# Finer-grained handoffs in the attention phase: per-bank QKV evacuation and reordered probability-times-value passes

A Trainium2 kernel in raw Bass, reviewed for correctness before it was run.

## The reference

~~~python
import numpy as np
import jax
import jax.numpy as jnp
def _softmax(x, axis=-1):
    return jax.nn.softmax(x, axis=axis)
def _gelu(x):
    return jax.nn.gelu(x, approximate=True)
def _silu(x):
    return jax.nn.silu(x)
def _sigmoid(x):
    return jax.nn.sigmoid(x)
def _layernorm(x, axis=-1, eps=1e-05):
    m = jnp.mean(x, axis=axis, keepdims=True)
    v = jnp.var(x, axis=axis, keepdims=True)
    return (x - m) / jnp.sqrt(v + eps)
def _scatter_add(tgt, idx, src, axis=0):
    return tgt.at[idx].add(src)
def _segment_sum(src, seg, n):
    return jax.ops.segment_sum(src, seg, n)
kernel_name = 'mk_adaln_attn_ffn_d1_seqx_r4_3b4c06'
def setup_inputs(seed: int=0):
    np.random.seed(seed)
    _w = jnp.asarray
    def _rec_inputs():
        import jax
        import jax.numpy as jnp
        _rk = jax.random.key(seed)
        x = -0.000125 + 0.9999 * jax.random.normal(jax.random.fold_in(_rk, 1), (32, 64, 1024), jnp.float32)
        _lenS = 64 - jax.random.randint(jax.random.fold_in(_rk, 7), (32,), 0, max(1, 64 // 4) + 1, jnp.int32)
        _lenS2 = 64 - jax.random.randint(jax.random.fold_in(_rk, 8), (32,), 0, max(1, 64 // 4) + 1, jnp.int32)
        itok_B_0_2 = jax.random.randint(jax.random.fold_in(_rk, 11), (32,), 0, 3, jnp.int32)
        itok_B_0_7 = jax.random.randint(jax.random.fold_in(_rk, 12), (32,), 0, 8, jnp.int32)
        return (x, itok_B_0_2, itok_B_0_7)
    x, itok_B_0_2, itok_B_0_7 = _rec_inputs()
    def _L0_cond_setup():
        import jax, jax.numpy as jnp
        import numpy as np
        B, S, D_IN, D_OUT = (4, 512, 1024, 1024)
        R, NUM_LABELERS = (32, 5)
        LORA_SCALING = 16 / 32
        key = jax.random.key(seed)
        k1, k2, k3, k4, k5 = jax.random.split(key, 5)
        x = jax.random.normal(k1, (B, S, D_IN), dtype=jnp.float32)
        labeler_index = jax.random.randint(k2, (B,), 0, NUM_LABELERS, dtype=jnp.int64)
        W = jax.random.normal(k3, (D_OUT, D_IN), dtype=jnp.float32) * 0.02
        lora_A = jax.random.normal(k4, (NUM_LABELERS, D_IN, R), dtype=jnp.float32) * 0.02
        lora_B_w = jax.random.normal(k5, (D_OUT, R), dtype=jnp.float32) * 0.02
        return {'x': x, 'labeler_index': labeler_index, 'W': W, 'lora_A': lora_A, 'lora_B_w': lora_B_w}
    _L0_cond_all = _L0_cond_setup()
    _L0_cond_in = {k: v for k, v in _L0_cond_all.items() if k in ('W', 'lora_A', 'lora_B_w')}
    del _L0_cond_all
    def _L0_attn_setup():
        import jax, jax.numpy as jnp
        import numpy as np
        import math
        D_MODEL = 1024
        NUM_HEADS = 32
        NUM_KV_HEADS = 8
        HEAD_DIM = D_MODEL // NUM_HEADS
        GROUP = NUM_HEADS // NUM_KV_HEADS
        SEQ_LEN = 512
        BATCH = 2
        ROPE_THETA = 10000.0
        def apply_rope(x, start_pos=0):
            b, h, s, hd = x.shape
            inv_freq = 1.0 / ROPE_THETA ** (jnp.arange(0, hd, 2, dtype=jnp.float32) / hd)
            pos = jnp.arange(start_pos, start_pos + s, dtype=jnp.float32)
            ang = pos[:, None] * inv_freq[None, :]
            cos = jnp.cos(ang).astype(x.dtype)
            sin = jnp.sin(ang).astype(x.dtype)
            xr = x[..., 0::2]
            xi = x[..., 1::2]
            out_r = xr * cos - xi * sin
            out_i = xr * sin + xi * cos
            return jnp.stack([out_r, out_i], axis=-1).reshape(b, h, s, hd)
        key = jax.random.key(seed)
        ks = jax.random.split(key, 5)
        qkv_dim = HEAD_DIM * (NUM_HEADS + 2 * NUM_KV_HEADS)
        scale = 1.0 / math.sqrt(D_MODEL)
        return {'x': jax.random.normal(ks[0], (BATCH, SEQ_LEN, D_MODEL), jnp.float32), 'w_qkv': jax.random.normal(ks[1], (qkv_dim, D_MODEL), jnp.float32) * scale, 'b_qkv': jax.random.normal(ks[2], (qkv_dim,), jnp.float32) * 0.01, 'w_o': jax.random.normal(ks[3], (D_MODEL, D_MODEL), jnp.float32) * scale, 'b_o': jax.random.normal(ks[4], (D_MODEL,), jnp.float32) * 0.01}
    _L0_attn_all = _L0_attn_setup()
    _L0_attn_in = {k: v for k, v in _L0_attn_all.items() if k in ('w_qkv', 'b_qkv', 'w_o', 'b_o')}
    del _L0_attn_all
    def _L0_cond2_setup():
        import jax, jax.numpy as jnp
        import numpy as np
        TOP_K = 2
        LANG_BIAS = 5.0
        SCALING = 32.0 / 16.0
        LANGUAGE_PAD_ID = -1
        key = jax.random.key(seed)
        ks = jax.random.split(key, 6)
        B, T, D, O, E, R = (4, 512, 1024, 1024, 8, 16)
        x = jax.random.normal(ks[0], (B, T, D), dtype=jnp.float32)
        language_ids = jax.random.randint(ks[1], (B,), 0, E).astype(jnp.int64)
        W = jax.random.normal(ks[2], (O, D), dtype=jnp.float32) * (1.0 / np.sqrt(D))
        Wr = jax.random.normal(ks[3], (E, D), dtype=jnp.float32) * (1.0 / np.sqrt(D))
        A = jax.random.normal(ks[4], (E, R, D), dtype=jnp.float32) * (1.0 / np.sqrt(D))
        Bm = jax.random.normal(ks[5], (O, R), dtype=jnp.float32) * 0.0
        Bm = jnp.broadcast_to(Bm, (E, O, R)) + jax.random.normal(ks[5], (E, O, R), dtype=jnp.float32) * 0.02
        return {'x': x, 'language_ids': language_ids, 'W': W, 'Wr': Wr, 'A': A, 'B': Bm}
    _L0_cond2_all = _L0_cond2_setup()
    _L0_cond2_in = {k: v for k, v in _L0_cond2_all.items() if k in ('W', 'Wr', 'A', 'B')}
    del _L0_cond2_all
    def _L0_ffn_setup():
        import jax, jax.numpy as jnp
        import numpy as np
        R = 16
        NUM_EXPERTS = 8
        TOP_K = 2
        LORA_ALPHA = 32
        SCALING = LORA_ALPHA / R
        key = jax.random.key(seed)
        ks = jax.random.split(key, 6)
        d_in, d_out = (1024, 1024)
        x = jax.random.normal(ks[0], (4, 512, d_in), dtype=jnp.float32)
        W_base = jax.random.normal(ks[1], (d_out, d_in), dtype=jnp.float32) * 0.02
        b_base = jax.random.normal(ks[2], (d_out,), dtype=jnp.float32) * 0.02
        W_router = jax.random.normal(ks[3], (NUM_EXPERTS, d_in), dtype=jnp.float32) * 0.01
        A = jax.random.normal(ks[4], (NUM_EXPERTS, R, d_in), dtype=jnp.float32) * 0.02
        B = jax.random.normal(ks[5], (NUM_EXPERTS, d_out, R), dtype=jnp.float32) * 0.02
        return {'x': x, 'W_base': W_base, 'b_base': b_base, 'W_router': W_router, 'A': A, 'B': B}
    _L0_ffn_all = _L0_ffn_setup()
    _L0_ffn_in = {k: v for k, v in _L0_ffn_all.items() if k in ('W_base', 'b_base', 'W_router', 'A', 'B')}
    del _L0_ffn_all
    return {'x': x, 'itok_B_0_2': itok_B_0_2, 'itok_B_0_7': itok_B_0_7, 'L0_cond_W': _L0_cond_in['W'], 'L0_cond_lora_A': _L0_cond_in['lora_A'], 'L0_cond_lora_B_w': _L0_cond_in['lora_B_w'], 'L0_attn_w_qkv': _L0_attn_in['w_qkv'], 'L0_attn_b_qkv': _L0_attn_in['b_qkv'], 'L0_attn_w_o': _L0_attn_in['w_o'], 'L0_attn_b_o': _L0_attn_in['b_o'], 'L0_cond2_W': _L0_cond2_in['W'], 'L0_cond2_Wr': _L0_cond2_in['Wr'], 'L0_cond2_A': _L0_cond2_in['A'], 'L0_cond2_B': _L0_cond2_in['B'], 'L0_ffn_W_base': _L0_ffn_in['W_base'], 'L0_ffn_b_base': _L0_ffn_in['b_base'], 'L0_ffn_W_router': _L0_ffn_in['W_router'], 'L0_ffn_A': _L0_ffn_in['A'], 'L0_ffn_B': _L0_ffn_in['B']}
def reference(x, itok_B_0_2, itok_B_0_7, L0_cond_W, L0_cond_lora_A, L0_cond_lora_B_w, L0_attn_w_qkv, L0_attn_b_qkv, L0_attn_w_o, L0_attn_b_o, L0_cond2_W, L0_cond2_Wr, L0_cond2_A, L0_cond2_B, L0_ffn_W_base, L0_ffn_b_base, L0_ffn_W_router, L0_ffn_A, L0_ffn_B):
    import jax
    import jax.numpy as jnp
    def _L0_cond_ref(x, labeler_index, W, lora_A, lora_B_w):
        import jax, jax.numpy as jnp
        import numpy as np
        B, S, D_IN, D_OUT = (4, 512, 1024, 1024)
        R, NUM_LABELERS = (32, 5)
        LORA_SCALING = 16 / 32
        base = jnp.einsum('bsi,oi->bso', x, W)
        labelers_A = lora_A[labeler_index]
        low = jnp.einsum('bsi,bir->bsr', x, labelers_A)
        delta = jnp.einsum('bsr,or->bso', low, lora_B_w) * LORA_SCALING
        return base + delta
    def _L0_attn_ref(x, w_qkv, b_qkv, w_o, b_o):
        import jax, jax.numpy as jnp
        import numpy as np
        import math
        D_MODEL = 1024
        NUM_HEADS = 32
        NUM_KV_HEADS = 8
        HEAD_DIM = D_MODEL // NUM_HEADS
        GROUP = NUM_HEADS // NUM_KV_HEADS
        SEQ_LEN = 512
        BATCH = 2
        ROPE_THETA = 10000.0
        def apply_rope(x, start_pos=0):
            b, h, s, hd = x.shape
            inv_freq = 1.0 / ROPE_THETA ** (jnp.arange(0, hd, 2, dtype=jnp.float32) / hd)
            pos = jnp.arange(start_pos, start_pos + s, dtype=jnp.float32)
            ang = pos[:, None] * inv_freq[None, :]
            cos = jnp.cos(ang).astype(x.dtype)
            sin = jnp.sin(ang).astype(x.dtype)
            xr = x[..., 0::2]
            xi = x[..., 1::2]
            out_r = xr * cos - xi * sin
            out_i = xr * sin + xi * cos
            return jnp.stack([out_r, out_i], axis=-1).reshape(b, h, s, hd)
        bs, seq_len, d_model = x.shape
        qkv = x @ w_qkv.T + b_qkv
        q_dim = NUM_HEADS * HEAD_DIM
        kv_dim = NUM_KV_HEADS * HEAD_DIM
        q, k, v = jnp.split(qkv, [q_dim, q_dim + kv_dim], axis=-1)
        q = q.reshape(bs, seq_len, NUM_HEADS, HEAD_DIM).transpose(0, 2, 1, 3)
        k = k.reshape(bs, seq_len, NUM_KV_HEADS, HEAD_DIM).transpose(0, 2, 1, 3)
        v = v.reshape(bs, seq_len, NUM_KV_HEADS, HEAD_DIM).transpose(0, 2, 1, 3)
        q = apply_rope(q, 0)
        k = apply_rope(k, 0)
        k = jnp.repeat(k, GROUP, axis=1)
        v = jnp.repeat(v, GROUP, axis=1)
        scores = jnp.einsum('bhqd,bhkd->bhqk', q, k) / math.sqrt(HEAD_DIM)
        causal = jnp.tril(jnp.ones((seq_len, seq_len), dtype=bool))
        scores = jnp.where(causal[None, None, :, :], scores, jnp.float32(-1e+20))
        attn = jax.nn.softmax(scores, axis=-1)
        out = jnp.einsum('bhqk,bhkd->bhqd', attn, v)
        out = out.transpose(0, 2, 1, 3).reshape(bs, seq_len, d_model)
        return out @ w_o.T + b_o
    def _L0_cond2_ref(x, language_ids, W, Wr, A, B):
        import jax, jax.numpy as jnp
        import numpy as np
        TOP_K = 2
        LANG_BIAS = 5.0
        SCALING = 32.0 / 16.0
        LANGUAGE_PAD_ID = -1
        base = jnp.einsum('btd,od->bto', x, W)
        E = Wr.shape[0]
        logits = jnp.einsum('btd,ed->bte', x.astype(jnp.float32), Wr.astype(jnp.float32))
        expert_targets = language_ids
        valid = expert_targets >= 0
        tgt = jnp.where(valid, expert_targets, 0)
        bias = jax.nn.one_hot(tgt, E, dtype=logits.dtype) * LANG_BIAS
        bias = jnp.where(valid[:, None], bias, 0.0)
        logits = logits + bias[:, None, :]
        topw, topi = jax.lax.top_k(logits, TOP_K)
        weights = jax.nn.softmax(topw, axis=-1)
        gates = jnp.sum(jax.nn.one_hot(topi, E, dtype=weights.dtype) * weights[..., None], axis=-2)
        gates = gates.astype(x.dtype)
        h = jnp.einsum('btd,erd->bter', x, A)
        lora_out = jnp.einsum('bter,bte,eor->bto', h, gates, B)
        return base + SCALING * lora_out
    def _L0_ffn_ref(x, W_base, b_base, W_router, A, B):
        import jax, jax.numpy as jnp
        import numpy as np
        R = 16
        NUM_EXPERTS = 8
        TOP_K = 2
        LORA_ALPHA = 32
        SCALING = LORA_ALPHA / R
        orig_shape = x.shape
        d_in = x.shape[-1]
        x_flat = x.reshape(-1, d_in)
        logits = x_flat @ W_router.T
        probs = jax.nn.softmax(logits, axis=-1)
        topk_probs, topk_idx = jax.lax.top_k(probs, TOP_K)
        topk_probs = topk_probs / jnp.sum(topk_probs, axis=-1, keepdims=True)
        onehot = jax.nn.one_hot(topk_idx, NUM_EXPERTS, dtype=x.dtype)
        combine = jnp.einsum('nk,nke->ne', topk_probs, onehot)
        h = jnp.einsum('nd,erd->ner', x_flat, A)
        hw = h * combine[:, :, None]
        expert_out = jnp.einsum('ner,eor->no', hw, B) * SCALING
        base_out = x_flat @ W_base.T + b_base
        out = base_out + expert_out
        return out.reshape(*orig_shape[:-1], W_base.shape[0])
    x = x + _L0_attn_ref(_L0_cond_ref(x, itok_B_0_2, L0_cond_W, L0_cond_lora_A, L0_cond_lora_B_w), L0_attn_w_qkv, L0_attn_b_qkv, L0_attn_w_o, L0_attn_b_o)
    x = x + _L0_ffn_ref(_L0_cond2_ref(x, itok_B_0_7, L0_cond2_W, L0_cond2_Wr, L0_cond2_A, L0_cond2_B), L0_ffn_W_base, L0_ffn_b_base, L0_ffn_W_router, L0_ffn_A, L0_ffn_B)
    return x
_drawn_inputs = setup_inputs
def setup_inputs(seed=0):
    import zlib
    import numpy as np
    out = dict(_drawn_inputs(seed))
    spreads = {}
    factors = {'L0_cond_lora_A': 4.409,
     'L0_cond_lora_B_w': 4.52,
     'L0_attn_b_qkv': 4.865,
     'L0_attn_b_o': 4.787,
     'L0_cond2_Wr': 5.097,
     'L0_ffn_b_base': 3.378}
    for name, (base, spread) in spreads.items():
        noise = np.random.default_rng([zlib.crc32(name.encode()), seed]).standard_normal(out[name].shape)
        drawn = base * np.exp(spread * noise) if base else spread * noise
        out[name] = jnp.asarray(drawn.astype(out[name].dtype))
    for name, factor in factors.items():
        out[name] = (out[name] * factor).astype(out[name].dtype)
    return out
~~~

## The kernel before

This version passed the check below.

Parts that the change does not touch are left out, as marked.

~~~python
import numpy as np
import concourse.bass as bass
from concourse import mybir
from collections import namedtuple
from contextlib import ExitStack
F32 = mybir.dt.float32
F32R = mybir.dt.float32r
BF16 = mybir.dt.bfloat16
I32 = mybir.dt.int32
ALU = mybir.AluOpType
ACT = mybir.ActivationFunctionType
AX = mybir.AxisListType
P = 128
BATCH, SEQ, D = 32, 64, 1024
TOK = BATCH * SEQ
UNITS = TOK // P
BPU = P // SEQ
KT = D // P
HEADS, KVH, HD = 32, 8, 32
GRP = HEADS // KVH
QUADS = KVH // 4
QKV = (HEADS + 2 * KVH) * HD
QK = (HEADS + KVH) * HD
BANK = 512
NCH = QKV // BANK
LAB, LR = 5, 32
EXP, ER = 8, 16
ERS = EXP * ER
GATED = EXP + ERS
FOUT = D + GATED
FCOLS = FOUT + GATED
FCH = 256
SCALE = float(HD) ** -0.5
LORA_SCALE = 0.5
MOE_SCALE = 2.0
LANG_BIAS = 5.0
HALF = KT // 2
# ... lines 38 to 42 left out
def build(nc, a):
    with ExitStack() as ctx:
        names = {}
        def sem(name):
            if name not in names:
                names[name] = ctx.enter_context(nc.semaphore(name))
            return names[name]
        a = dict(a, attn=nc.dram_tensor("attn_scratch", (UNITS, P, KT * P), F32, kind="Internal").ap())
        psum = ctx.enter_context(nc.psum_tensor("psum", [P, 8, BANK], F32))
        with ExitStack() as shared:
            _, lb1_h = (shared.enter_context(nc.sbuf_tensor(n, shape, dt)) for n, shape, dt in (
                ("slots_0_1", [P, 2, D], F32), ("lb_h", [P, KT, P], F32R)))
        ring = ctx.enter_context(nc.sbuf_tensor("ring", [P, 4, D], F32))
        with ExitStack() as shared:
            _, x1, x1_out, a_raw, index = (shared.enter_context(nc.sbuf_tensor(n, shape, dt)) for n, shape, dt in (
                ("x_place", [P, 2, D], F32), ("x1", [P, D], F32), ("x1_out", [P, D], F32),
                ("a_raw", [P, BPU, KT, LR], F32), ("index", [1, BATCH], I32)))
        with ExitStack() as shared:
            _, wo_raw = (shared.enter_context(nc.sbuf_tensor(n, shape, F32)) for n, shape in (
                ("c_h_place", [P, 4, D]), ("wo_raw", [P, 2, D])))
        c = ctx.enter_context(nc.sbuf_tensor("c_high_low", [P, 2, 2, KT, FCH], F32R))
# ... lines 64 to 98 left out
class Fold:
    TILES = KT + 1
    GROUP = 3
    SETS = ((0, 1, 2), (5, 6, 7))
    FIRST = 4
    def __init__(self, sem, tag, psum, ring, c, odd, w_dram, c_dram, lb_dram, last_width,
# ... lines 105 to 110 left out
        self.sums = sums
        if sums is not None:
            self.copied, self.summed = sem(f"{tag}_copied"), sem(f"{tag}_summed")
        self.lr = lb_dram.shape[2]
# ... lines 115 to 142 left out
    def tile(self, e, i, width, last):
        return self.sums[:, i % self.GROUP, 0:width] if last and self.sums is not None else self.tile_ps(e, i, width)
    def tile_ps(self, e, i, width):
        return self.psum[:, self.SETS[(e + i // self.GROUP) % 2][i % self.GROUP], 0:width]
# ... lines 147 to 185 left out
    def high_later(self, act, beside_last, before_end=None):
        def step(j, e, width, last):
            ch = 2 * j + e
            for i in range(self.TILES):
                if last and before_end and i == self.TILES - self.GROUP:
                    before_end()
                if last and self.sums is not None:
                    if i % self.GROUP == 0:
                        for n in range(i, i + self.GROUP):
# ... lines 195 to 198 left out
                self.high_out(act, i, j, e, width, self.tile(e, i, width, last))
# ... lines 200 to 231 left out
    def low_later(self, dve, before_end=None):
        def step(j, e, width, last):
            ch = 2 * j + e
            for i in range(self.TILES):
                if last and before_end and i == self.TILES - self.GROUP:
                    before_end()
                if last and self.sums is not None and i % self.GROUP == 0:
                    for n in range(i, i + self.GROUP):
                        self.add_up(dve, e, n, width)
                dve.wait_ge(self.out_high, ch * self.TILES + i + 1)
                self.low_out(dve, i, j, e, width, self.tile(e, i, width, last))
# ... lines 243 to 252 left out
    def products(self, pe, out, i, k, e, width, start, only=None, beside=False):
# ... lines 254 to 261 left out
        else:
            passes = ((sh, ch, out), (sh, cl, out), (sl, ch, out))
        for n in range(len(passes)) if only is None else (only,):
            stationary, moving, to = passes[n]
            mm = pe.matmul(to, stationary, moving, start=start and n == 0, stop=k == KT - 1 and n == len(passes) - 1, skip_group_check=True)
        if k == KT - 1 and n == len(passes) - 1:
            mm.then_inc(self.done, 1)
        return mm
    def first(self, pe, k):
        if k % HALF == 0:
# ... lines 272 to 283 left out
    def later(self, pe):
        def step(j, e, width, last):
            ch = 2 * j + e
            for g in range(0, self.TILES, self.GROUP):
                for k in range(KT):
                    if g == 0 and k % HALF == 0:
                        pe.wait_ge(self.chunk_low, 2 * ch + k // HALF + 1)
                    for i in range(g, g + self.GROUP):
                        if k == 0 and not (isinstance(ch, int) and ch == 1 and g == 0):
                            pe.wait_ge(self.out_low, ch * self.TILES + i + 1 - 2 * self.GROUP)
                        beside = last and self.sums is not None
                        mm = self.products(pe, self.tile_ps(e, i, 2 * width if beside else width), i, k, e, width, k == 0, beside=beside)
                    if last and g + self.GROUP == self.TILES and k < KT - 1:
                        mm.then_inc(self.w_free, 1)
        self.later_chunks(pe, step)
def fold_qkv(nc, a, sem, keep, psum, ring, c, lb_h):
    def sb(name, shape, dt=F32R, stack=keep):
        return stack.enter_context(nc.sbuf_tensor(name, shape, dt))
    with nc.sbuf_tensor("w_raw", [P, KT, D], F32) as raw:
# ... lines 303 to 366 left out
def attention(nc, a, sem, keep, psum, ring, c_h, c_l, a_raw, index, fold1, fold2):
    def sb(name, shape, dt=F32):
        return keep.enter_context(nc.sbuf_tensor(name, shape, dt))
# ... lines 370 to 377 left out
    NH = HEADS + KVH
    rot_t = sb("rot_t", [P, 2, NH, HD // 2])
    roped = sb("roped", [P, NH, HD // 2, 2])
    q_h, q_l = (sb(n, [P, BPU, QUADS * GRP, SEQ], F32R) for n in ("q_h", "q_l"))
    keys = sb("keys", [P, QUADS * P])
    k_h, k_l = (sb(n, [P, QUADS, BPU, 4, SEQ], F32R) for n in ("k_h", "k_l"))
    v_hl = sb("v_hl", [P, 2, QUADS, 2, 2, HD], F32R)
    vb_h, vb_l = (sb(n, [P, BPU, QUADS, 2, 4, HD], F32R) for n in ("vb_h", "vb_l"))
    prob = sb("prob", [P, BPU, 2, KVH, SEQ])
    smax, ssum, sinv = (sb(n, [P, BPU, 2, KVH]) for n in ("smax", "ssum", "sinv"))
    pt_h, pt_l = (sb(n, [P, QUADS, 2, 2, P], F32R) for n in ("pt_h", "pt_l"))
    attn = ring[:, 2, :].rearrange("p (k b t) -> p k b t", k=KT, b=BPU)
    cos, sin = sb("cos", [P, HD // 2]), sb("sin", [P, HD // 2])
# ... lines 391 to 404 left out
    low_copied, low_t, low_high, low_ready = sem("low_copied"), sem("low_t"), sem("low_high"), sem("low_ready")
    qkv_done, qkv_out = sem("qkv_done"), sem("qkv_out")
    bank_out, low_done = sem("bank_out"), sem("low_done")
    rot_re, rot_im, rotated = sem("rot_re"), sem("rot_im"), sem("rotated")
# ... lines 409 to 411 left out
    s_done, s_max, s_sub, s_exp, s_sum, s_inv, s_norm = (
        sem(n) for n in ("s_done", "s_max", "s_sub", "s_exp", "s_sum", "s_inv", "s_norm"))
    pt_done, pt_high, pt_low = sem("pt_done"), sem("pt_high"), sem("pt_low")
    pv_done, pv_out, stored = sem("pv_done"), sem("pv_out"), sem("attn_stored")
    consts = [(b_bc[:, :], a["b_qkv"].partition_broadcast(P)), (cos[:, :], a["cos"]), (sin[:, :], a["sin"]),
# ... lines 417 to 425 left out
    TURNS = [(0, ["k0", "k1", 0, 1]), (1, [2, 3, 4, 5]), (0, [6, 7])]
    def steps(engine, step):
        step(0, True, False, False, True)
        step(1, True, True, False, True)
        with engine.Fori(2, UNITS - 1) as u:
            step(u, True, True, True, True)
        step(UNITS - 1, True, True, True, False)
        step(UNITS, False, True, True, False)
        step(UNITS + 1, False, False, True, False)
    def ks(half):
        return slice(half * HALF, (half + 1) * HALF)
# ... lines 437 to 494 left out
    def scalar(act):
# ... lines 496 to 502 left out
        def probs_high(w, b):
            act.wait_ge(pt_done, 2 * w + b + 1)
            act.activation(pt_h[:, :, :, :, :].rearrange("p q j g t -> p q (j g t)"), t_ps[:, :, :], ACT.Copy).then_inc(pt_high, 1)
        def exp_scores(v, b, sums):
            act.wait_ge(s_sub, 2 * v + b + 1)
# ... lines 508 to 514 left out
        def step(u, main, score, value, nxt):
# ... lines 516 to 535 left out
            if score:
                act.wait_ge(qk_t, 3 * v + 1)
                need(act, k_low, v)
                act.activation(keys[:, :], t_ps[:, 0, 0:QUADS * P], ACT.Copy).then_inc(k_out, 1)
                queries(v, 0, 2, 0, 2).then_inc(qk_high, 1)
                act.wait_ge(qk_t, 3 * v + 2)
# ... lines 542 to 550 left out
                for b in range(BPU):
                    for h in range(2):
                        last = act.activation(diag(vb_h, b, h), v_hl[b * SEQ:(b + 1) * SEQ, 0, :, :, h, :].bitcast(F32), ACT.Copy)
                last.then_inc(vb_high, 1)
                if not main:
# ... lines 556 to 585 left out
    def gpsimd(pool):
# ... lines 587 to 595 left out
            rows = prob[:, b, :, :, :].rearrange("p g c k -> p (g c) k")
            pool.tensor_tensor(rows, rows, sinv[:, b, :, :].rearrange("p g c -> p (g c)").unsqueeze(2).to_broadcast([P, 2 * KVH, SEQ]),
                               ALU.mult).then_inc(s_norm, 1)
        def step(u, main, score, value, nxt):
            v = u - 1
            if score:
                pool.wait_ge(rot_re, v + 1)
                pool.tensor_tensor(roped[:, :, :, 0], roped[:, :, :, 0], rot_t[:, 0, :, :], ALU.subtract).then_inc(rotated, 1)
                pool.wait_ge(rot_im, v + 1)
                pool.tensor_tensor(roped[:, :, :, 1], roped[:, :, :, 1], rot_t[:, 1, :, :], ALU.add).then_inc(rotated, 1)
            if nxt:
                split_x(u + 1, 0)
            if score:
                normalise(v, 0)
            if nxt:
                split_a(u + 1)
                split_x(u + 1, 1)
            if score:
                normalise(v, 1)
        split_x(0, 0)
        split_a(0)
        split_x(0, 1)
        pool.wait_ge(fold1.done, fold1.TILES * fold1.chunks)
        pool.memset(vb_h[:, :, :, :, :, :].bitcast(F32), 0.0).then_inc(vb_zero, 1)
        pool.memset(vb_l[:, :, :, :, :, :].bitcast(F32), 0.0).then_inc(vb_zero, 1)
        steps(pool, step)
    def vector(dve):
        def rotate(v, part):
            pairs = qkv[:, 0:QK].rearrange("p (h i two) -> p h i two", i=HD // 2, two=2)
            for n, (dst, table) in enumerate(((roped[:, :, :, part], (cos, sin)[part]), (rot_t[:, part, :, :], (sin, cos)[part]))):
                last = dve.tensor_tensor(dst, pairs[:, :, :, n], table[:, :].unsqueeze(1).to_broadcast([P, NH, HD // 2]), ALU.mult)
            last.then_inc((rot_re, rot_im)[part], 1)
        def probs_low(w, b):
            dve.wait_ge(pt_high, 2 * w + b + 1)
            dve.tensor_tensor(pt_l[:, :, :, :, :].rearrange("p q j g t -> p q (j g t)"), t_ps[:, :, :],
                              pt_h[:, :, :, :, :].bitcast(F32).rearrange("p q j g t -> p q (j g t)"), ALU.subtract).then_inc(pt_low, 1)
        def queries(v, turn, at, n0, n1):
            dve.tensor_tensor(q_l[:, :, n0:n1, :].rearrange("p b n t -> p n b t"), q_ps(turn, at, n1 - n0),
                              q_h[:, :, n0:n1, :].bitcast(F32).rearrange("p b n t -> p n b t"), ALU.subtract).then_inc(qk_low, 1)
        def flat(b):
            return prob[:, b, :, :, :].rearrange("p g c k -> p (g c) k")
        def row(t, b):
            return t[:, b, :, :].rearrange("p g c -> p (g c)")
        def inverse_sum(v, b, summed=False):
            dve.wait_ge(s_exp, 2 * v + b + 1)
            if not summed:
                dve.tensor_reduce(row(ssum, b), flat(b), AX.X, ALU.add).then_inc(s_sum, 1)
                dve.wait_ge(s_sum, UNITS + b if isinstance(v, int) and v == UNITS - 1 else v + 1)
            dve.reciprocal(row(sinv, b), row(ssum, b)).then_inc(s_inv, 1)
        def step(u, main, score, value, nxt):
            v, w = u - 1, u - 2
            if value:
                if score and not main:
                    fold2.low_w(dve, 0)
                probs_low(w, 0)
            if score:
                dve.wait_ge(qkv_out, v + 1)
                dve.wait_ge(const_in, 16 * len(consts))
                need(dve, rotated, 2 * v)
                need(dve, qk_t, 3 * v)
                rotate(v, 0)
                rotate(v, 1)
                dve.wait_ge(v_high, v + 1)
                dve.tensor_tensor(v_hl[:, 1, :, :, :, :].rearrange("p q j h d -> p (q j h d)"), qkv[:, QK:QKV],
                                  v_hl[:, 0, :, :, :, :].rearrange("p q j h d -> p (q j h d)").bitcast(F32), ALU.subtract).then_inc(v_low, 1)
            if value and not score:
                fold2.low_w(dve, 7)
                inverse_sum(w, 1)
                fold2.low_lora(dve)
            if score and not main:
                fold2.low_w(dve, 1)
            if value:
                probs_low(w, 1)
            if score and not main:
                fold2.low_w(dve, 2)
                fold2.low_w(dve, 3)
            if value and not score:
                fold2.low_chunk(dve, 1, 1)
            if score:
                dve.wait_ge(qk_high, 3 * v + 1)
                queries(v, 0, 2, 0, 2)
                dve.wait_ge(qk_high, 3 * v + 2)
                queries(v, 1, 0, 2, 6)
                for c in range(4):
                    dve.wait_ge(k_high, 4 * v + c + 1)
                    last = dve.scalar_tensor_tensor(k_l[:, :, :, c, :].rearrange("p q b t -> p (q b) t"), k_tiles(), hmask[:, c:c + 1],
                                                    k_h[:, :, :, c, :].bitcast(F32).rearrange("p q b t -> p (q b) t"), ALU.mult, ALU.subtract)
                last.then_inc(k_low, 1)
                dve.wait_ge(qk_high, 3 * v + 3)
                queries(v, 0, 0, 6, 8)
                dve.wait_ge(v_low, v + 1)
                dve.wait_ge(vb_zero, 2)
                need(dve, pv_done, 2 * v)
                for b in range(BPU):
                    for h in range(2):
                        last = dve.tensor_copy(diag(vb_l, b, h), v_hl[b * SEQ:(b + 1) * SEQ, 1, :, :, h, :].bitcast(F32))
                last.then_inc(vb_low, 1)
                if not main:
                    fold2.low_w(dve, 4)
                scores = s_ps[:, :, :].rearrange("p g (c k) -> p (g c) k", k=SEQ)
                def less_max(b):
                    dve.wait_ge(s_done, 2 * v + b + 1)
                    dve.tensor_reduce(row(smax, b), scores, AX.X, ALU.max).then_inc(s_max, 1)
                    dve.wait_ge(s_max, 2 * v + b + 1)
                    dve.tensor_tensor(flat(b), scores, row(smax, b).unsqueeze(2).to_broadcast([P, 2 * KVH, SEQ]), ALU.subtract).then_inc(s_sub, 1)
                less_max(0)
                if main:
                    less_max(1)
                    inverse_sum(v, 0, True)
                else:
                    fold2.low_w(dve, 5)
                    inverse_sum(v, 0)
                    fold2.low_w(dve, 6)
                    less_max(1)
            if score and main:
                inverse_sum(v, 1)
            if main:
                dve.wait_ge(low_high, u + 1)
                rows = slice(2 * LR, 3 * LR)
                dve.tensor_tensor(lows[rows, :], low_ps[rows, :], lows[rows, :].bitcast(F32), ALU.subtract).then_inc(low_ready, 1)
                dve.wait_ge(qkv_done, u + 1)
                need(dve, v_high, u)
                need(dve, v_low, u)
                need(dve, rot_im, u)
                dve.wait_ge(const_in, 16 * len(consts))
                for n in range(NCH):
                    to, bias = (t[:, n * BANK:(n + 1) * BANK].rearrange("p (o c) -> p o c", o=2) for t in (qkv, b_bc))
                    dve.tensor_tensor(to, out[n] if n < NCH - 1 else psum[:, 2:4, 0:FCH], bias, ALU.add).then_inc(bank_out if n < NCH - 1 else qkv_out, 1)
        fold2.low_chunk(dve, 0, 0)
        steps(dve, step)
    def tensor(pe):
        PASSES = ((x_h, w_h), (x_h, w_l), (x_l, w_h))
        def moving(w, n, k):
            chunks, end = w
            return chunks[:, 2 * n:2 * n + 2, k, :] if n < 2 else chunks[:, 4, k, :] if n == 2 else end[:, k, :]
        def parts(k):
            every = range(len(PASSES))
            if k == 0:
                return [[(n, p) for n in pieces for p in every] for pieces in ((0,), (1,), (2, 3))]
            if k < KT - 1:
                return [[(n, p) for n in range(4)] for p in every]
            rest = [[(n, p) for n in range(3)] for p in every]
            return [[(3, p) for p in every] + rest[0]] + rest[1:]
        def project(u, k, part):
            if k % HALF == 0 and part == 0:
                pe.wait_ge(x_low, 2 * u + k // HALF + 1)
            if k == 0 and part == 0:
                pe.wait_ge(a_low, u + 1)
            if isinstance(u, int) and u == 0 and part == 0:
                pe.wait_ge(fold1.out_low, (fold1.chunks - 1) * fold1.TILES + max(k + 1, 2 * fold1.GROUP))
            for n, p in parts(k)[part]:
                first = k == 0 and p == 0
                if first and n < NCH - 1:
                    need(pe, bank_out, (NCH - 1) * (u - 1) + n + 1)
                elif first:
                    need(pe, qkv_out, u)
                to = out[n] if n < 3 else psum[:, 3, 0:FCH + BPU * LR]
                sx, w = PASSES[p]
                mm = pe.matmul(to, sx[:, k, :], moving(w, n, k), start=first, stop=False, skip_group_check=True)
                if k == KT - 1 and n == 3 and p == len(PASSES) - 1:
                    mm.then_inc(low_done, 1)
            if k == KT - 1 and part == 0:
                transpose_down(u)
            if k % HALF == HALF - 1 and part == len(PASSES) - 1:
                mm.then_inc(half_done, 1)
        def transpose_qk(v, turns):
            if 0 in turns:
                pe.wait_ge(rotated, 2 * v + 2)
                need(pe, pt_low, 2 * v)
            flat = roped[:, :, :, :].rearrange("p h i two -> p (h i two)")
            for turn in turns:
                to, tiles = TURNS[turn]
                if turn == 2:
                    pe.wait_ge(qk_low, 3 * v + 1)
                for at, n in enumerate(tiles):
                    col = (QUADS * GRP + int(n[1]) if isinstance(n, str) else n) * P
                    mm = pe.transpose(t_ps[:, to, at * P:(at + 1) * P], flat[:, col:col + P], ident[:, :])
                mm.then_inc(qk_t, 1)
        def scores(v, b):
            if b == 0:
                pe.wait_ge(qk_low, 3 * v + 3)
                pe.wait_ge(k_low, v + 1)
                need(pe, pv_out, 2 * v)
            else:
                pe.wait_ge(s_sub, 2 * v + 1)
            for g in range(2):
                pe.matmul(s_ps[:, g, :], mask_l[:, :], mask_r[:, :], start=True, stop=False)
                for q in range(QUADS):
                    o = s_ps[:, g, q * 4 * SEQ:(q + 1) * 4 * SEQ]
                    cols = slice(q * GRP + 2 * g, q * GRP + 2 * g + 2)
                    for n, (qq, kk) in enumerate(((q_h, k_h), (q_h, k_l), (q_l, k_h))):
                        mm = pe.matmul(o, qq[:, b, cols, :].rearrange("p g t -> p (g t)"), kk[:, q, b, :, :].rearrange("p c t -> p (c t)"),
                                       start=False, stop=q == QUADS - 1 and n == 2)
            mm.then_inc(s_done, 1)
        def transpose_p(v, b):
            pe.wait_ge(s_norm, 2 * v + b + 1)
            if b == 1:
                pe.wait_ge(pt_low, 2 * v + 1)
            for q in range(QUADS):
                for j in range(2):
                    for g in range(2):
                        at = (j * 2 + g) * P
                        c = q * 4 + j * 2
                        mm = pe.transpose(t_ps[:, q, at:at + P], prob[:, b, g, c:c + 2, :].rearrange("p c k -> p (c k)"), ident[:, :])
            mm.then_inc(pt_done, 1)
        def attend(v, b):
            pe.wait_ge(pt_low, 2 * v + b + 1)
            if b == 0:
                pe.wait_ge(vb_high, v + 1)
                pe.wait_ge(vb_low, v + 1)
                pe.wait_ge(s_sub, 2 * v + 2)
            n = 0
            for q in range(QUADS):
                for j in range(2):
                    for vv, pp in ((vb_h, pt_h), (vb_h, pt_l), (vb_l, pt_h)):
                        mm = pe.matmul(s_ps[:, b, q * 4 * SEQ:(q + 1) * 4 * SEQ], vv[:, b, q, j, :, :].rearrange("p c d -> p (c d)"),
                                       pp[:, q, j, :, :].rearrange("p g t -> p (g t)"), start=n % 6 == 0, stop=n % 6 == 5)
                        n += 1
            mm.then_inc(pv_done, 1)
        def transpose_down(u):
            if isinstance(u, int) and u == 0:
                pe.wait_ge(const_in, 16 * len(consts))
                pe.wait_ge(mask_ready, 1)
                pe.wait_ge(fold1.out_low, fold1.chunks * fold1.TILES)
            pe.wait_ge(low_copied, u + 1)
            pe.transpose(low_ps, low4[:, :, :].rearrange("p n r -> p (n r)"), ident[:, :]).then_inc(low_t, 1)
        def up(u):
            pe.wait_ge(low_ready, u + 1)
            for n in range(4):
                cols = pb[:, n * BANK:(n + 1) * BANK].rearrange("p (o c) -> p o c", o=2) if n < 2 else pb[:, (n + 2) * FCH:(n + 3) * FCH]
                mm = pe.matmul(out[n], lows[:, :], cols, start=False, stop=True, skip_group_check=True)
            mm.then_inc(qkv_done, 1)
        BESIDE = {(0, 0): [(transpose_p, 2, 0)], (1, 0): [(attend, 2, 0), (transpose_p, 2, 1)],
                  (2, 1): [(attend, 2, 1), (transpose_qk, 1, (0, 1))], (3, 1): [(transpose_qk, 1, (2,))],
                  (4, 0): [(scores, 1, 0)], (5, 1): [(scores, 1, 1)]}
        def last_values():
            v = UNITS - 1
            transpose_p(v, 0)
            fold2.first(pe, KT - 2)
            attend(v, 0)
            fold2.first(pe, KT - 1)
            transpose_p(v, 1)
            pe.wait_ge(pv_out, 2 * v + 1)
            fold2.first_lora(pe)
            attend(v, 1)
        def step(u, main, score, value, nxt):
            if not main and not score:
                last_values()
                return
            for k in range(KT):
                for part in range(3):
                    for what, back, which in BESIDE.get((k, part), []):
                        if (back == 1 and score) or (back == 2 and value):
                            what(u - back, which)
                    if main:
                        project(u, k, part)
                if not main and k < KT - 2:
                    if k == 0:
                        pe.wait_ge(qkv_out, UNITS)
                    fold2.first(pe, k)
            if main:
                up(u)
        steps(pe, step)
        pe.wait_ge(pv_out, 2 * UNITS)
    return Programs(sync, scalar, gpsimd, vector, tensor), begin
def fold_ffn(nc, a, sem, keep, psum, ring, c, wo_raw):
    def sb(name, shape, dt=F32R):
        return keep.enter_context(nc.sbuf_tensor(name, shape, dt))
    early = [wo_raw[:, 1, :], ring[:, 0, :], ring[:, 1, :]]
    with nc.sbuf_tensor("w2_raw", [P, KT - len(early), D], F32) as raw:
        w_raw = early + [raw[:, k, :] for k in range(KT - len(early))]
    g_h, g_l = sb("g_h", [P, FOUT]), sb("g_l", [P, FOUT])
    lb_h, lb_l = sb("lb2_h", [P, KT, P]), sb("lb2_l", [P, KT, P])
    spare = sb("spare", [P, (KT - 1) * D - 2 * FOUT - 2 * KT * P], F32)
    sums, spare = spare[:, 0:Fold.GROUP * GATED].rearrange("p (n c) -> p n c", c=GATED), spare[:, Fold.GROUP * GATED:]
    w_h, w_l = sb("w2_h", [P, KT, D]), sb("w2_l", [P, KT, D])
    fr_h, fr_l = sb("fr_h", [P, KT, FCOLS]), sb("fr_l", [P, KT, FCOLS])
    def part(fr):
        return lambda i, j, e, w: fr[:, i, bass.ds((2 * j + e) * FCH, w)] if w == FCH else fr[:, i, FOUT:FCOLS]
    def up(g):
        return lambda j, e, w: g[:, bass.ds((2 * j + e) * FCH, w)]
    fold = Fold(sem, "f2", psum, ring, c, 1, a["w_2"], a["last_t"], a["b2_up"], GATED,
                w_raw, w_h, w_l, lb_h, lb_l, part(fr_h), part(fr_l), up(g_h),
                lambda j, e, w, src: [(up(g_l)(j, e, w), up(g_h)(j, e, w), src)], sums)
    fold.fr_h, fold.fr_l, fold.g_h, fold.g_l, fold.spare, fold.early = fr_h, fr_l, g_h, g_l, spare, len(early)
    return fold
def folding_ffn(fold, begin_next, first_weights):
    def sync(sp):
        def step(j, e, width, last):
            if j > 0:
                fold.load_next_chunk(sp, 2 * j + e)
        fold.later_chunks(sp, step)
    def scalar(act):
        fold.high_first(act)
        fold.high_later(act, begin_next, lambda: first_weights[0](act))
    def gpsimd(pool):
        pass
    def vector(dve):
        fold.low_first(dve)
        fold.low_later(dve, lambda: first_weights[1](dve))
    def tensor(pe):
        fold.later(pe)
    return Programs(sync, scalar, gpsimd, vector, tensor)
WEIGHTS = KT + 3
def weight_slot(n):
    return (n % 4, n // 4 + 1) if n < KT else (2 + n % 2, KT // 4 + 1 + (n - KT) // 2)
def weight_piece(ring, wo_raw, a, n):
    at = weight_slot(n)[0]
    slot = wo_raw[:, at, :] if at < 2 else ring[:, at - 2, :]
    if n < KT:
        return slot, a["wo_t"][:, n, :]
    if n == WEIGHTS - 1:
        return slot, a["bf_up"]
    h = n - KT
    return (slot[:, 0:HALF * GATED].rearrange("p (k c) -> p k c", k=HALF), a["gate2_t"][:, h * HALF:(h + 1) * HALF, :])
def load_attn(sp, sem, a, ring, u, half):
    cols = slice(half * HALF * P, (half + 1) * HALF * P)
    sp.dma_start(ring[:, 3, cols], a["attn"][bass.ds(u, 1), :, cols].rearrange("o p c -> (o p) c")).then_inc(sem(f"at_in{half}"), 16)
def load_tokens(sp, sem, a, ring, u):
    sp.dma_start(ring[:, 2, :], a["x_tok"][bass.ds(u, 1), :, :].rearrange("o p d -> (o p) d")).then_inc(sem("xt_in"), 16)
def feed_forward(nc, a, sem, keep, psum, ring, c_h, c_l, wo_raw, x1, x1_out, fold2):
    def sb(name, shape, dt=F32):
        return keep.enter_context(nc.sbuf_tensor(name, shape, dt))
    used = [0]
    def take(*shape, dt=F32):
        at, used[0] = used[0], used[0] + int(np.prod(shape))
        assert used[0] <= fold2.spare.shape[1]
        flat = fold2.spare[:, at:used[0]]
        flat = flat if dt is F32 else flat.bitcast(dt)
        return flat if len(shape) == 1 else flat.rearrange("p (m n) -> p m n", m=shape[0])
    fr_h, fr_l, g_h, g_l = fold2.fr_h, fold2.fr_l, fold2.g_h, fold2.g_l
    wo_h, wo_l = fold2.w_h, fold2.w_l
    at_raw = by_tile(ring[:, 3, :])
    x_raw = ring[:, 2, :]
    at_h, at_l = (by_tile(part) for part in halves(c_h, 0))
    bf_h, bf_l = halves(c_l, 0)
    x1t_h, x1t_l = (by_tile(part) for part in halves(c_l, 1))
    bo_bc, bb_bc = take(D), take(D)
    ident = take(P)
    before = take(EXP, EXP)
    experts = take(EXP)
    lang, lang_f = take(UNITS, dt=I32), take(UNITS)
    lang_bias = sb("lang_bias", [P, UNITS, EXP])
    lg, ex, rank, pick, gate = (sb(n, [P, EXP]) for n in ("lg", "ex", "rank", "pick", "gate"))
    above, ties = sb("above", [P, EXP, EXP]), sb("ties", [P, EXP, EXP])
    top, total, share = sb("top", [P, 1]), sb("total", [P, 1]), sb("share", [P, 1])
    z = sb("z", [P, EXP, ER])
    zt_h, zt_l = fold2.lb_h[:, 0, :], fold2.lb_h[:, 1, :]
    w_ps = psum[:, 3:5, :]
    b_ps = psum[:, 0:3, :]
    x_ps = psum[:, 5:7, :]
    z_ps = psum[:, 7, :]
# ... lines 948 to 958 left out
    FIRST = 4
    ROUTE_STEPS = 13
# ... lines 961 to 965 left out
    def steps(engine, step):
        step(0, True, False, True)
        with engine.Fori(1, UNITS - 1) as u:
            step(u, True, True, True)
        step(UNITS - 1, True, True, False)
        step(UNITS, False, True, False)
    def ks(half):
        return slice(half * HALF, (half + 1) * HALF)
# ... lines 974 to 1153 left out
    def tensor(pe):
        def project(u, n, k):
# ... lines 1156 to 1161 left out
            for s, w in ((at_h, wo_h), (at_h, wo_l), (at_l, wo_h)):
                mm = pe.matmul(w_ps[:, n, :], s[:, k, :], w[:, k, n * BANK:(n + 1) * BANK],
                               start=k == 0 and s is at_h and w is wo_h, stop=k == KT - 1 and s is at_l)
            if k == KT - 1:
                mm.then_inc(wo_done, 1)
        def transpose_z(v, r):
            pe.wait_ge(route_step, (v * 2 + r + 1) * ROUTE_STEPS)
            need(pe, z_low, 2 * v + r)
            pe.transpose(z_ps[:, 0:P], z[:, :, :].rearrange("p e r -> p (e r)"), ident[:, :]).then_inc(z_t, 1)
        def second_up(v):
            pe.wait_ge(z_low, 2 * v + 1)
            for n in (2, 0, 1):
                cols = slice(n * BANK, min((n + 1) * BANK, FOUT))
                o = b_ps[:, 2, GATED:2 * GATED] if n == 2 else b_ps[:, n, :]
                for s, w in ((zt_h, g_h), (zt_h, g_l), (zt_l, g_h)):
                    mm = pe.matmul(o, s[:, :], w[:, cols], start=False, stop=n == 2 and s is zt_l, skip_group_check=n == 2)
                if n == 2:
                    mm.then_inc(up_done, 1)
        def last_up(v):
            pe.wait_ge(z_low, 2 * v + 2)
            for n in range(2):
                for s, w in ((zt_h, bf_h), (zt_h, bf_l), (zt_l, bf_h)):
                    mm = pe.matmul(b_ps[:, n, :], s[:, :], w[:, n * BANK:(n + 1) * BANK], start=False, stop=s is zt_l)
                mm.then_inc(base_done, 1)
        def transpose_x1(u, half):
            pe.wait_ge(x1_ready, 2 * u + half + 1)
            need(pe, x1_low, 2 * u - 1 + half)
            for k in range(half * HALF, (half + 1) * HALF):
                at = (k % HALF) * P
                mm = pe.transpose(x_ps[:, half, at:at + P], x1[:, k * P:(k + 1) * P], ident[:, :])
            mm.then_inc(x1_t, 1)
        def forward(u):
            need(pe, route_step, 2 * u * ROUTE_STEPS)
            def piece(n, k):
                for s, w in ((x1t_h, fr_h), (x1t_h, fr_l), (x1t_l, fr_h)):
                    first = k == 0 and s is x1t_h and w is fr_h
                    if first and n < 2:
                        need(pe, out_ready, 2 * u - 1 + n)
                    cols = slice(n * BANK, min((n + 1) * BANK, FCOLS))
                    mm = pe.matmul(b_ps[:, n, 0:cols.stop - cols.start], s[:, k, :], w[:, k, cols],
                                   start=first, stop=n == 2 and k == KT - 1 and s is x1t_l)
                return mm
            for half in range(2):
                pe.wait_ge(x1_low, 2 * u + half + 1)
                if isinstance(u, int) and u == 0:
                    pe.wait_ge(w_low, KT + half + 1)
                for k in range(half * HALF, (half + 1) * HALF):
                    mm = piece(2, k)
                if half == 1:
                    mm.then_inc(f_done, 1)
                for n in range(2):
                    for k in range(half * HALF, (half + 1) * HALF):
# ... lines 1214 to 1243 left out
def kernel(**inputs):
# ... lines 1245 to 1248 left out
    tensors = {n: nc.dram_tensor(f"in_{n}", v.shape, mybir.dt.from_np(v.dtype), kind="ExternalInput").ap() for n, v in arrays.items()}
    tensors["out"] = nc.dram_tensor("out", (UNITS, P, D), F32, kind="ExternalOutput").ap()
# ... lines 1251 to 1253 left out
def layout(x):
    def by_k(w):
        return w.reshape(KT, P, -1).transpose(1, 0, 2)
    def heads_first(w):
        w = w.reshape(QUADS, 4, GRP, HD, -1)
        return w.transpose(0, 2, 1, 3, 4).reshape(HEADS * HD, -1)
    tok = x["x"].reshape(UNITS, P, D)
# ... lines 1261 to 1304 left out
~~~

## The change

The change lets two consumers start earlier. The Vector engine adds the bias to each QKV bank as soon as that bank's up-projection matmul has finished, by counting `qkv_done` three times per unit instead of once. In `attend`, the passes that need only the high part of the probabilities run first, after `pt_high`. The wait for `pt_low` moves to just before the one pass that reads `pt_l`, and the accumulation runs across the whole bank with a single start.

~~~diff
--- before.py
+++ after.py
@@ -712,14 +712,14 @@
             if main:
                 dve.wait_ge(low_high, u + 1)
                 rows = slice(2 * LR, 3 * LR)
                 dve.tensor_tensor(lows[rows, :], low_ps[rows, :], lows[rows, :].bitcast(F32), ALU.subtract).then_inc(low_ready, 1)
-                dve.wait_ge(qkv_done, u + 1)
                 need(dve, v_high, u)
                 need(dve, v_low, u)
                 need(dve, rot_im, u)
                 dve.wait_ge(const_in, 16 * len(consts))
                 for n in range(NCH):
+                    dve.wait_ge(qkv_done, NCH * u + n + 1)
                     to, bias = (t[:, n * BANK:(n + 1) * BANK].rearrange("p (o c) -> p o c", o=2) for t in (qkv, b_bc))
                     dve.tensor_tensor(to, out[n] if n < NCH - 1 else psum[:, 2:4, 0:FCH], bias, ALU.add).then_inc(bank_out if n < NCH - 1 else qkv_out, 1)
         fold2.low_chunk(dve, 0, 0)
         steps(dve, step)
@@ -798,19 +798,21 @@
                         c = q * 4 + j * 2
                         mm = pe.transpose(t_ps[:, q, at:at + P], prob[:, b, g, c:c + 2, :].rearrange("p c k -> p (c k)"), ident[:, :])
             mm.then_inc(pt_done, 1)
         def attend(v, b):
-            pe.wait_ge(pt_low, 2 * v + b + 1)
+            pe.wait_ge(pt_high, 2 * v + b + 1)
             if b == 0:
                 pe.wait_ge(vb_high, v + 1)
                 pe.wait_ge(vb_low, v + 1)
                 pe.wait_ge(s_sub, 2 * v + 2)
             n = 0
-            for q in range(QUADS):
-                for j in range(2):
-                    for vv, pp in ((vb_h, pt_h), (vb_h, pt_l), (vb_l, pt_h)):
+            for vv, pp in ((vb_h, pt_h), (vb_l, pt_h), (vb_h, pt_l)):
+                if pp is pt_l:
+                    pe.wait_ge(pt_low, 2 * v + b + 1)
+                for q in range(QUADS):
+                    for j in range(2):
                         mm = pe.matmul(s_ps[:, b, q * 4 * SEQ:(q + 1) * 4 * SEQ], vv[:, b, q, j, :, :].rearrange("p c d -> p (c d)"),
-                                       pp[:, q, j, :, :].rearrange("p g t -> p (g t)"), start=n % 6 == 0, stop=n % 6 == 5)
+                                       pp[:, q, j, :, :].rearrange("p g t -> p (g t)"), start=n == 0, stop=pp is pt_l and j == 1, skip_group_check=True)
                         n += 1
             mm.then_inc(pv_done, 1)
         def transpose_down(u):
             if isinstance(u, int) and u == 0:
@@ -823,9 +825,10 @@
             pe.wait_ge(low_ready, u + 1)
             for n in range(4):
                 cols = pb[:, n * BANK:(n + 1) * BANK].rearrange("p (o c) -> p o c", o=2) if n < 2 else pb[:, (n + 2) * FCH:(n + 3) * FCH]
                 mm = pe.matmul(out[n], lows[:, :], cols, start=False, stop=True, skip_group_check=True)
-            mm.then_inc(qkv_done, 1)
+                if n != 2:
+                    mm.then_inc(qkv_done, 1)
         BESIDE = {(0, 0): [(transpose_p, 2, 0)], (1, 0): [(attend, 2, 0), (transpose_p, 2, 1)],
                   (2, 1): [(attend, 2, 1), (transpose_qk, 1, (0, 1))], (3, 1): [(transpose_qk, 1, (2,))],
                   (4, 0): [(scores, 1, 0)], (5, 1): [(scores, 1, 1)]}
         def last_values():
~~~

## The check

The check is the build for the chip, then a run in the instruction-level simulator with its race detector on. The run must end, and the outputs must be finite and agree with the reference within bounds. The ways it can end:

A. it passes
B. a data race: two accesses to the same memory (SBUF, PSUM or DRAM) that nothing orders, a PSUM bank conflict among them
C. a semaphore race: a wait that different increments can meet, or an increment or clear that is not ordered with a wait and can change what the wait sees
D. deadlock or hang: instructions wait on each other for ever, whether the build finds the cycle, the simulator stops, or the run times out
E. NaN or inf turns up in an output or on the way
F. wrong values: finite, but they differ from the reference by more than the check allows
G. a read of memory that was never written or still holds another tile's data, or an access out of bounds
H. the build refuses the kernel: no space, an operand or instruction that the hardware rules do not allow, or a check of the builder such as low-precision accumulation
I. the chip stops the program with an error

## The review, before the run

**`qkv_done` counts.** `NCH` is 1536/512 = 3. `up` issues n = 0..3 and increments when `n != 2`, so three increments come per unit, after n = 0, 1 and 3. DVE waits `NCH * u + n + 1`.
- For u = 0 the waits are 1, 2, 3; for u = 1 they are 4, 5, 6; the last value is 48 at u = 15.
- The third wait guards `psum[:, 2:4, 0:FCH]`, which holds out[2] and out[3]. The n = 3 increment covers n = 2, because matmuls complete in program order. The old single increment relied on the same fact.
- No other wait on `qkv_done` appears in the code shown. A stale `u + 1` wait elsewhere would now pass too early.

**QKV PSUM banks.** DVE can now read bank 0 while PE writes banks 1 to 3, and bank 1 while PE writes 2 and 3. Engines never share a bank. Reuse by `project(u + 1)` still waits for `bank_out` (2u+1, 2u+2) and `qkv_out` (u+1), whose increments are unchanged.

**SBUF `qkv`.** The guards `need(dve, v_high, u)`, `v_low` and `rot_im` still stand before the first write. Only the PE wait moved after them.

**`pt_h`.** ACT writes it after `pt_done`, and PE now waits directly on `pt_high, 2 * v + b + 1`. For reuse, the write for (v,1) waits for `transpose_p(v, 1)`. That follows `attend(v, 0)` on PE and itself waits for `pt_low, 2 * v + 1`, so both the matmul reads and the DVE read are finished. For (v+1,0), `transpose_p` follows `attend(v, 1)`, which has waited for `pt_low` 2v+2 before its last pass.

**`pt_l`.** The only pass that reads it is last, after `pe.wait_ge(pt_low, 2 * v + b + 1)`. `pp is pt_l` compares the same tensor object, so the wait is issued exactly once per call. DVE's next write waits for `pt_high`, then `pt_done`, then the later PE transpose, so the previous readers are done.

**`vb_h`, `vb_l`, `s_ps`.** `vb_low` is still awaited at b = 0, before the second pass uses `vb_l`. `s_sub, 2 * v + 2` shows that DVE has finished reading both score banks. Evacuation of the earlier unit is covered by `need(pe, pv_out, 2 * v)` in `scores`. While DVE subtracts from `t_ps`, PE writes `s_ps`; these are separate PSUM views in the bank plan.

**Accumulation bits; this deserves the least trust.** Each b owns one bank, split into two 256-column halves by q. Previously each half had its own start and finished before the other began. Now the halves interleave, so two starts would be wrong: the second would clear the first half's bits.
- The code uses `start=n == 0` only. The first matmul (q = 0, j = 0) clears the written bits of the whole 2 KiB bank over all 128 partitions.
- The first q = 1 matmul, n = 2, finds clear bits and overwrites the old scores. This is the one-start idiom for disjoint columns on the Trainium skill's page "PSUM — Partial Sum Buffer".
- `n` is reset per call, so the bank for b = 1 gets its own start.
- Each half receives six products: three passes times two j. The last pass stops each half at j = 1.
- `skip_group_check=True` is needed for the q = 1 half. `project` and `second_up` already use the flag.

**Deadlock.** PE now waits for `pt_high` earlier and `pt_low` later. DVE's `probs_low` needs only `pt_high`, which depends on a PE transpose issued before `attend`. In `last_values` the PE order of transposes, fold work and attends is unchanged. DVE's low-rank correction and `low_ready` still come before its `qkv_done` waits, so `up` is not blocked.

**Numerics and shapes.** The same three float32r products are summed in another order. Operand shapes stay 128 stationary columns and 256 moving columns. There are no new buffers.

Chances: A 0.90, B 0.02, C 0.01, D 0.01, E 0.01, F 0.03, G 0.005, H 0.01, I 0.005.

Forecast: A

## The result

The version passed the check.

## Which parts matter

Each of these was run through the same check:

- the change without its part at lines 802 to 802 (from `pe.wait_ge(pt_low, 2 * v + b + 1)`) of the kernel before: passed the check
- the change without its part at lines 808 to 812 (from `for q in range(QUADS):`) of the kernel before: read memory that it had not written, or went out of bounds ("RuntimeError: Attempt to read data for sbuf tensor pt_l (id: 67) accessed memory that's potentially conflicting with /   - w_l (line 301, ")
- the change without its part at lines 827 to 827 (from `mm.then_inc(qkv_done, 1)`) of the kernel before: deadlocked ("DeadlockException: Deadlock detected! / simulate(): machine quiescent with 58 timeline(s) still parked — deadlock: /   core 0 I-1281: parked on SemWait { wait: SyncWait { sync_type: semaphore, id: 193, ant_name: Some("rot_re"), wait_mode: sem_ge_imm, wait_value: Some(1), wait_reg: None }, receive_overhead_ns: 35 }")

## Why

The change makes two waits finer. Each holds because a new count or a moved wait replaces exactly what the old one covered.

**`pt_l` in `attend`.** The Vector engine writes `pt_l` only after `pt_high`, the same semaphore that now lets PE into `attend`. At that moment nothing orders the two on `pt_l`. The order comes from the line inside the pass loop: `pe.wait_ge(pt_low, 2 * v + b + 1)` under `if pp is pt_l:`. The runs decide this:
- With the loop put back to its old form and the early `pt_high` wait kept, the second matmul reads `pt_l` with no wait on its writer. That run stopped on a read of `pt_l`, "potentially conflicting with" `w_l`.
- With the entry wait left at `pt_low`, the check passes. So the earlier entry is not needed for correctness.

**Accumulation in one bank.** The new order is pass, then q, then j. So n = 0, 1 go to the first half, 2, 3 to the second, and so on to 11. `start=n == 0` clears the written bits of the bank. Then n = 2 finds clear bits and overwrites the old scores, and every later product adds.

Keeping `start=n % 6 == 0` under the new order would have started again at n = 6, a second-half product of the second pass. That would clear the bits of both halves. Then n = 6 would replace the sum of n = 2 and 3, and n = 8 would replace the sum of n = 0, 1, 4 and 5 (not run). The loop and the flags were left out together, so no run isolates the flags.

**`qkv_done`.** `up` increments after n = 0, 1 and 3, three times a unit. The Vector engine waits `NCH * u + n + 1`: 1, 2, 3 for unit 0, and 46, 47, 48 for unit 15. The third wait covers out[2] as well, because matmuls complete in program order (the Trainium skill, "TensorE: Matmul & The Clock Gate"). Moving the wait below the `need` lines is harmless, since only other waits stand between its old place and the first add that reads those banks.

The run with the single increment restored deadlocked, and the counts give the cycle:
- In step 0 the Vector engine adds bank 0 and then parks at `qkv_done` 2, before its add for n = 1.
- The next increment lies later in PE's order, in `up(1)`, after `project(1, ...)`.
- Inside `project(1, ...)`, piece n = 1 needs `bank_out` 2·0 + 1 + 1 = 2, which only the parked add for n = 1 gives.

So the Vector engine waits for PE and PE waits for the Vector engine. The printed waiter, parked on `rot_re` at 1, fits gpsimd in step 1. `rot_re` comes from the Vector engine's `rotate` in its own step 1, which it never reaches. That waiter is downstream of the cycle.

**Reuse.** The next write of `pt_h` or `pt_l` follows a later `transpose_p` on PE. That transpose stands after the previous `attend`, whose last pass still waited for `pt_low`. The old protection therefore remains, only later inside the function.

**Not settled.** The bodies of `need` and the bank views behind `s_ps`, `t_ps` and `out` are in lines left out. That no two engines meet in one bank there rests on the passing run with its race detector. No run removes the `pt_high` wait alone.

## On a chip

A simulator pass does not show the chip's rounding of the reordered float32r sums, nor whether the earlier starts save time; nothing shown measures either. The Trainium skill's page "PSUM — Partial Sum Buffer" says a wrong start flag gives wrong numbers with no error and that two engines in one bank and quadrant at the same time collide, so a first run on a chip still needs its own comparison with the reference.

## The review in hindsight

The review was right. It was decided by counting the three increments of `up` against `NCH * u + n + 1`, and by finding that the only pass reading `pt_l` has its own wait in front of it. The runs with a part left out bear out both: without the extra increments the kernel deadlocks, and without the reordered loop and the wait inside it `pt_l` is read too early.

On the accumulation bits it named n = 0 as the one start and n = 2 as the overwrite, and counted six products for each half. It called this the place that deserved the least trust. No run tests it alone, though the passing result agrees.

One small gap: "these are separate PSUM views in the bank plan" is asserted for `t_ps` and `s_ps`, whose definitions are in lines left out. The changed order lets PE write `s_ps` while the Vector engine still reads `t_ps`, so that sentence leaned on the names. The race detector's silence supports it.

## What to carry to other kernels

When a wait is moved from one producer to an earlier one, list every operand read behind it and find the wait that now covers each. Here the operand of the later producer needed its own wait, and without it the read came too early. When one increment becomes several, change the producer and every wait value together and count them for the first and last trip; the run with only the waits changed deadlocked. When accumulation loops are reordered so that groups in one PSUM bank interleave, number the matmuls again, and check that each bank and 32-partition quadrant has a single start, on the first matmul issued there, and that the groups write disjoint columns.
